# A change to a kernel

A Trainium2 kernel in raw Bass. Each change is traced through the code before it is run; then its result is given, and at the end why.

## The inputs

The reference program's inputs, by name, type and shape:

~~~text
x: float32 [64, 512, 512]
ctx_1024: float32 [64, 77, 512]
L0_xattn_Wq: float32 [512, 16, 32]
L0_xattn_Wk: float32 [512, 4, 32]
L0_xattn_Wv: float32 [512, 4, 32]
L0_xattn_Wo: float32 [32, 512]
L0_ffn_weight: float32 [512, 512]
L0_ffn_bias: float32 [512]
~~~

## The kernel

This version passes the check below. Parts that the changes do not touch are left out, as marked.

~~~python
from contextlib import ExitStack
import numpy as np
import concourse.bass as bass
from concourse import mybir
B, S, E = 64, 512, 512
CTX = 77
HEADS, GROUPS, D = 4, 4, 32
HD = HEADS * D
P = 128
EC = E // P
TPB = S // P
NP_ = B * TPB // 2
NT = B * TPB
SC = HEADS * CTX
VC = D + 2
CHUNKS = 3
CR = -(-SC // CHUNKS)
STARTS = [c * CR if (c + 1) * CR <= SC else SC - CR for c in range(CHUNKS)]
CROWS = B * CTX
CT = CROWS // P
CLAST = CROWS - CT * P
XS = 4
UN = 2 * XS
GRP = NP_ // UN
SLOTS = 16
KEPT = SLOTS
RING = SLOTS // XS
ZEROED = 7
BR = 9
KFIRST = 8
WQ_SUM, WQ_MEAN, WQ_CENTRE = 9, 14, 16
FW_SUM, FW_MEAN, FW_CUT, FW_TERN = 13, 19, 21, 22
BIAS_ROWS = 17
FW_T = FW_TERN + 4
KV_AHEAD = (20, 30)
PROJ, SCORE, VALUE, HEAD, RESID, STAT, RSTD = range(7)
EPS = 1e-5
MAGIC = float(12582912 + 0x6600)
HALF_OFFSET = 1536.0
ROPE_BASE = 10000.0
def segments():
    out = []
    for c, start in enumerate(STARTS):
        for h in range(HEADS):
            lo, hi = max(c * CR, CTX * h), min(start + CR, CTX * (h + 1))
            if lo < hi:
                out.append((c, lo - start, hi - lo, h, lo - CTX * h))
    return out
def build(nc, x, ctx_in, wq, wk, wv, wo, fw, fb, ident_d, qcos_d, qsin_d, kcos_d, ksin_d, out):
    F32, F32R = mybir.dt.float32, mybir.dt.float32r
    F16, BF16 = mybir.dt.float16, mybir.dt.bfloat16
    ALU, ACT, AX = mybir.AluOpType, mybir.ActivationFunctionType, mybir.AxisListType
    SEGS = segments()
    K_DMAS, V_DMAS = HEADS, len(SEGS)
    xv = x.rearrange("b (p t) e -> b p t e", p=P)
    ov = out.rearrange("b (p t) e -> b p t e", p=P)
    ctx_rows = ctx_in.rearrange("b s e -> (b s) e")
    stack = ExitStack()
    with stack:
        def sb(name, shape, dt=F32):
            return stack.enter_context(nc.sbuf_tensor(name, shape, dt))
        def pb(name):
            return stack.enter_context(nc.psum_tensor(name, [P, 512], F32))
        def sem(name):
            return stack.enter_context(nc.semaphore(name))
        k_scr = nc.dram_tensor("k_scr", (P, 2, CROWS), F32, kind="Internal").ap()
        v_scr = nc.dram_tensor("v_scr", (CROWS, HEADS, VC), F32, kind="Internal").ap()
        x_sb = sb("x_sb", [P, XS, TPB, E])
        with nc.sbuf_tensor("wkv_parts", [P, 2, EC, 2 * HD], F32R) as wkv_r, \
                nc.sbuf_tensor("cT_parts", [P, 2, 2, EC, P], F32R) as cT_parts:
            pass
        PARTS = 2 * EC * 2 * HD + 2 * 2 * EC * P
        x1_sb = sb("x1_sb", [P, SLOTS * TPB * E])
        xT_sb = sb("xT_sb", [P, 2, EC, P])
        q_sb = sb("q_sb", [P, 2 * HD])
        qa_sb = sb("qa_sb", [P, 2 * HD])
        qb_sb = sb("qb_sb", [P, 2 * HD])
        qT_sb = sb("qT_sb", [P, 2, 2 * P], F32R)
# ... lines 79 to 106 left out
        ones_sb = sb("ones_sb", [P, P])
# ... lines 108 to 111 left out
        wbar = sb("wbar", [P, D])
# ... lines 113 to 117 left out
        at = [PARTS]
        def early(*shape):
            n = int(np.prod(shape))
            v = x1_sb[:, at[0]:at[0] + n]
            at[0] += n
            names = "abcd"[:len(shape)]
            return v.rearrange(f"p ({' '.join(names)}) -> p {' '.join(names)}",
                               **{k: s for k, s in zip(names, shape)})
        wq_m = early(HD)
        wq_sb = early(EC, HEADS, GROUPS, D)
        wkv = early(EC, 2, HD)
        kcos = early(CT + 1, D)
        ksin = early(CT + 1, D)
        ctx_sb = early(4, E)
        cT_r = [cT_parts[:, m, :, :, :] for m in range(2)]
        ks_sb = early(2, HD)
        ka_sb = early(2, HD)
        kb_sb = early(2, HD)
        kr_sb = early(2, HD)
        kT_sb = early(2, 2, P)
        kT_r = kT_sb.bitcast(F32R)
        v_sb = early(4, HEADS, VC)
        vw_sb = early(2, HEADS, D)
        wo4 = early(E)
        woc = early(E)
        wo_m = early(1)
        wo_t = early(D)
        fbias = early(E)[0:BR, :]
        bpart16 = early(E // 2).bitcast(BF16)[0:BR, :]
        fw_sb = early(EC, E)
# ... lines 148 to 151 left out
        assert at[0] <= SLOTS * TPB * E
        qm_sb = x_sb[:, 3, :, :].rearrange("p (a b) e -> p a b e", a=2)
        q16T_sb = x_sb[:, 0, :, :].bitcast(F16).rearrange("p a (t c r) -> p (a t) c r", t=2, c=EC)
        u_sb = x_sb[:, 1, :, :]
        st_a = x_sb[:, 2, 0, 0:NT]
        bank = [pb(f"bank{n}") for n in range(8)]
        ident_in, ktable_in, qtable_in = sem("ident_in"), sem("ktable_in"), sem("qtable_in")
        wq_in, wkv_in, wo_in, fw_in, fb_in = (sem(n) for n in ("wq_in", "wkv_in", "wo_in", "fw_in", "fb_in"))
        c_in = [sem(f"c_in{n}") for n in range(4)]
        k_out = [sem(f"k_out{n}") for n in range(2)]
        v_out = [sem(f"v_out{n}") for n in range(4)]
        x_in = [sem(f"x_in{n}") for n in range(XS)]
        k_in = [sem(f"k_in{n}") for n in range(2)]
        v_in = [sem(f"v_in{n}") for n in range(2)]
        x1_out = [sem(f"x1_out{n}") for n in range(XS)]
        x1_in = [sem(f"x1_in{n}") for n in range(XS)]
        y_out = [sem(f"y_out{n}") for n in range(XS)]
        zeroed = sem("zeroed")
        prep = sem("prep")
        wo_ready, fsum_ready, fsum_done, f_tern = (
            sem(n) for n in ("wo_ready", "fsum_ready", "fsum_done", "f_tern"))
        fT_done, fT_copied = sem("fT_done"), sem("fT_copied")
        cT_done, cT_copied, kv_done, kr_ready, v_ready, v_copied, kT_done, kT_copied, kv_read = (
            sem(n) for n in ("cT_done", "cT_copied", "kv_done", "kr_ready", "v_ready", "v_copied",
                             "kT_done", "kT_copied", "kv_read"))
        k_copied, k_mul, klo_ready, qlo_ready = (sem(n) for n in ("k_copied", "k_mul", "klo_ready", "qlo_ready"))
        whi_ready, wlo_ready, clo_ready = sem("whi_ready"), sem("wlo_ready"), sem("clo_ready")
        stats_ready, rs_ready = sem("stats_ready"), sem("rs_ready")
        xT_done_t, xT_copied_t, q_done, q_copied = (
            sem(n) for n in ("xT_done_t", "xT_copied_t", "q_done", "q_copied"))
        rope_mul, qr_ready, qT_done, qT_copied = (
            sem(n) for n in ("rope_mul", "qr_ready", "qT_done", "qT_copied"))
        sc_done_t, mx_ready, sub_done_t, exp_done_t = (
# ... lines 185 to 198 left out
        def at_least(eng, s, n):
            if isinstance(n, int) and n <= 0:
                return
            eng.wait_ge(s, n)
        def steps(eng, step):
            for k in range(UN):
                step(k, k, 0)
            with eng.Fori(1, GRP) as g:
                for k in range(UN):
                    step(g * UN + k, k, g)
            for k in range(RSTD):
                step(NP_ + k, k, GRP)
        def stage(i, k, g, lag):
            if isinstance(i, int) and not 0 <= i - lag < NP_:
                return None
            return i - lag, (k - lag) % UN, g + (k - lag) // UN
        def x1_at(kj, gj, t=None):
            off = (gj % RING) * (UN * 2 * E) + kj * 2 * E
            if t is None:
                return x1_sb[:, bass.ds(off, 2 * E)]
            return x1_sb[:, bass.ds(off + t * E, E)]
        def x1_turn(g, k):
            return ((g + (B - KEPT) // XS) % RING) * (XS * TPB * E) + k * TPB * E
        def stat_of(a, j, t, back):
            return a[:, bass.ds((j - SLOTS if back else j + B - KEPT) * TPB + t, 1)]
        block = stack.enter_context(nc.Block())
        @block.sync
        def _(sp):
            sp.dma_start(ident[:, :], ident_d).then_inc(ident_in, 16)
            for n in range(4):
                sp.dma_start(ctx_sb[:, n, :], ctx_rows[P * n:P * n + P, :]).then_inc(c_in[n], 16)
                if n == 1:
                    sp.dma_start(kcos[:, 0:KFIRST, :], kcos_d[:, 0:KFIRST, :]).then_inc(ktable_in, 16)
                    sp.dma_start(ksin[:, 0:KFIRST, :], ksin_d[:, 0:KFIRST, :]).then_inc(ktable_in, 16)
            def x_load(b):
                sp.dma_start(x_sb[:, b, :, :], xv[b]).then_inc(x_in[b], 16)
            def kv_step(b, k):
                at_least(sp, sc_done_t, 4 * (b - 2) + 4)
                for h in range(HEADS):
                    sp.dma_start(k_blk[D * h:D * h + D, k % 2, :, CTX * h:CTX * h + CTX],
                                 k_scr[D * h:D * h + D, :, bass.ds(b * CTX, CTX)]).then_inc(k_in[k % 2], 16)
                at_least(sp, pv_done, 2 * (b - 2) + 2)
                for c, r, n, h, a in SEGS:
                    sp.dma_start(v_blk[r:r + n, k % 2, c, h, :], v_scr[bass.ds(b * CTX + a, n), h, :])\
                      .then_inc(v_in[k % 2], 16)
            sp.wait_ge(zeroed, ZEROED)
            wq_rows = wq.rearrange("(c p) h g d -> p c (h g d)", p=P)
            fw_rows = fw.rearrange("(c p) k -> p c k", p=P)
            for j in range(CT + 3):
                if j + 4 <= CT:
                    rows = P if j + 4 < CT else CLAST
                    sp.wait_ge(cT_done, j + 1)
                    sp.dma_start(ctx_sb[0:rows, j % 4, :], ctx_rows[(j + 4) * P:(j + 4) * P + rows, :])\
                      .then_inc(c_in[j % 4], 16)
                if 2 <= j:
                    rows = P if j - 2 < CT else CLAST
                    sp.wait_ge(klo_ready, j - 1)
                    sp.dma_start(k_scr[:, :, (j - 2) * P:(j - 2) * P + rows], kT_sb[:, j % 2, :, 0:rows])\
                      .then_inc(k_out[j % 2], 16)
                if j <= CT:
                    rows = P if j < CT else CLAST
                    sp.wait_ge(v_copied, j + 1)
                    sp.wait_ge(v_ready, j + 1)
                    sp.dma_start(v_scr[j * P:j * P + rows, :, :], v_sb[0:rows, j % 4, :, :])\
                      .then_inc(v_out[j % 4], 16)
                if j == 1:
                    sp.dma_start(kcos[:, KFIRST:CT + 1, :], kcos_d[:, KFIRST:CT + 1, :]).then_inc(ktable_in, 16)
                elif j == 2:
                    sp.dma_start(ksin[:, KFIRST:CT + 1, :], ksin_d[:, KFIRST:CT + 1, :]).then_inc(ktable_in, 16)
                elif 3 <= j < 3 + EC:
                    sp.dma_start(wq_sb[:, j - 3, :, :, :].rearrange("p h g d -> p (h g d)"), wq_rows[:, j - 3, :])\
                      .then_inc(wq_in, 16)
                elif 8 <= j < 8 + EC:
                    sp.dma_start(fw_sb[:, j - 8, :], fw_rows[:, j - 8, :]).then_inc(fw_in, 16)
                elif j == 12:
                    sp.dma_start(fbias, fb.unsqueeze(0).broadcast_to([BR, E])).then_inc(fb_in, 16)
                    sp.dma_start(qcos[:, :, :], qcos_d).then_inc(qtable_in, 16)
                    sp.dma_start(qsin[:, :, :], qsin_d).then_inc(qtable_in, 16)
                elif j in (16, 22, 28, 34):
                    x_load((j - 16) // 6)
                elif j in KV_AHEAD:
                    b = KV_AHEAD.index(j)
                    for m in range(2):
                        sp.wait_ge(k_out[m], 16)
                        sp.wait_ge(v_out[m], 16)
                    kv_step(b, b)
            sp.wait_ge(k_out[0], 16 * (CT // 2 + 1))
            sp.wait_ge(k_out[1], 16 * ((CT + 1) // 2))
            for n in range(4):
                sp.wait_ge(v_out[n], 16 * ((CT - n) // 4 + 1))
            for k in range(XS):
                sp.sem_inc(x1_out[k], 16 * RING)
            def batch_step(b, k, g, load=True, store=True):
                at_least(sp, added_t, 4 * (b - XS) + 4)
                if load:
                    sp.dma_start(x_sb[:, k, :, :].rearrange("p t e -> p (t e)"),
                                 xv[bass.ds(b, 1)].rearrange("b p t e -> p (b t e)")).then_inc(x_in[k], 16)
                if store:
                    store_x1(b - XS, k, g - 1)
            def store_x1(b, k, g):
                sp.dma_start(ov[bass.ds(b, 1)].rearrange("b p t e -> p (b t e)"),
                             x1_sb[:, bass.ds((g % RING) * (XS * TPB * E) + k * TPB * E, TPB * E)])\
                  .then_inc(x1_out[k], 16)
# ... lines 302 to 310 left out
            def result_out(g, k, b):
                sp.wait_ge(sum_done_t, (g * XS + k) * TPB + TPB)
                sp.dma_start(ov[bass.ds(b, 1)].rearrange("b p t e -> p (b t e)"),
                             x1_sb[:, bass.ds(x1_turn(g, k), TPB * E)]).then_inc(y_out[k], 16)
            def x1_back(g, k):
                sp.wait_ge(y_out[k], (g - RING) * 16 + 16)
                sp.dma_start(x1_sb[:, bass.ds(x1_turn(g, k), TPB * E)],
                             ov[bass.ds(g * XS + k - SLOTS, 1)].rearrange("b p t e -> p (b t e)"))\
                  .then_inc(x1_in[k], 16)
            for k in range(XS):
                sp.wait_ge(x1_out[k], 16 * RING + 16 * ((B - KEPT) // XS))
            LAG = 2
# ... lines 323 to 340 left out
        def _(pool):
            pool.memset(ones_sb[:, :], 1.0).then_inc(zeroed, 1)
            pool.memset(v_sb[:, :, :, D + 1:D + 2], 1.0).then_inc(zeroed, 1)
            pool.memset(k_blk[:, :, :, :], 0.0).then_inc(zeroed, 1)
            pool.memset(v_blk[:, :, :, :, :], 0.0).then_inc(zeroed, 1)
            pool.memset(mhalf[:, :], -0.5).then_inc(zeroed, 1)
            pool.memset(bones[:, :], 0.0).then_inc(zeroed, 1)
            pool.memset(brow[:, :], 0.0).then_inc(zeroed, 1)
            pool.wait_ge(zeroed, ZEROED)
            def swapped(ap):
                return ap.rearrange("p (a b) -> p a b", b=2)[:, :, ::-1]
            def ctx_step(j, n, rows=P):
                pool.wait_ge(k_copied, j + 1)
                at_least(pool, kr_ready, j - 1)
                for table, dst in ((kcos, ka_sb), (ksin, kb_sb)):
                    row = table[0:rows, bass.ds(j, 1), :]
                    pool.tensor_tensor(dst[0:rows, n, :].rearrange("p (h d) -> p h d", h=HEADS),
                                       ks_sb[0:rows, n, :].rearrange("p (h d) -> p h d", h=HEADS),
                                       row.broadcast_to([rows, HEADS, D]), ALU.mult).then_inc(k_mul, 1)
                at_least(pool, kT_done, j - 1)
                pool.wait_ge(k_mul, 2 * j + 2)
                pool.tensor_tensor(kr_sb[0:rows, n, :].rearrange("p (a b) -> p a b", b=2),
                                   ka_sb[0:rows, n, :].rearrange("p (a b) -> p a b", b=2),
                                   swapped(kb_sb[0:rows, n, :]), ALU.add).then_inc(kr_ready, 1)
            pool.wait_ge(ktable_in, 32)
            for j in range(CT + 1):
                if j == KFIRST:
                    pool.wait_ge(ktable_in, 64)
                ctx_step(j, j % 2, P if j < CT else CLAST)
            pool.wait_ge(qtable_in, 32)
            def step(i, k, g):
                proj, score, value, head, resid, stat, rstd = (stage(i, k, g, lag) for lag in range(RSTD + 1))
                if rstd:
                    j, kj, gj = rstd
                    pool.wait_ge(var_ready, j + 1)
                    pool.tensor_tensor(rs2[:, bass.ds(2 * j, 2)], ve2_sb[:, kj % 2, :], mhalf[:, :], ALU.pow)\
                        .then_inc(rs2_ready, 1)
                if head:
                    j, kj, gj = head
                    pool.wait_ge(rinv_ready, j + 1)
                    pool.tensor_tensor(pw_sb[:, :, :, :].rearrange("p t h d -> p (t h) d"),
                                       pv_sb[:, :, :, 0:D + 1].rearrange("p t h d -> p (t h) d"),
                                       rinv_sb[:, :, :].rearrange("p t h -> p (t h)").unsqueeze(2)
                                       .broadcast_to([P, 2 * HEADS, D + 1]), ALU.mult).then_inc(o_part, 1)
                    pool.wait_ge(o_part, 2 * j + 1)
                    pool.tensor_tensor(pw2_sb[:, :, :, :], pw_sb[:, :, 0:2, :], pw_sb[:, :, 2:4, :],
                                       ALU.add).then_inc(o_part, 1)
                if score:
                    j, kj, gj = score
                    pool.wait_ge(stats_ready, 2 * j + 2)
                    pool.tensor_tensor(rs_sb[:, kj, :], ve_sb[:, kj % 4, :], mhalf[:, :], ALU.pow)\
                        .then_inc(rs_ready, 1)
                if head:
                    j, kj, gj = head
                    pool.wait_ge(o_part, 2 * j + 2)
                    pool.tensor_tensor(o_sb[:, :, :], pw2_sb[:, :, 0, :], pw2_sb[:, :, 1, :],
                                       ALU.add).then_inc(o_ready, 1)
                    at_least(pool, oT_done, j)
                    pool.tensor_tensor(ost_sb[:, :, :, 0, :],
                                       pw2_sb[:, :, 0, 0:D].unsqueeze(2).broadcast_to([P, 2, 2, D]),
                                       pw2_sb[:, :, 1, 0:D].unsqueeze(2).broadcast_to([P, 2, 2, D]),
                                       ALU.add).then_inc(o_ready, 1)
                    pool.wait_ge(o_ready, 2 * j + 2)
                    pool.tensor_tensor(ost_sb[:, :, :, 1, :],
                                       o_sb[:, :, 0:D].unsqueeze(2).broadcast_to([P, 2, 2, D]),
                                       ost_sb[:, :, :, 0, :].bitcast(F32), ALU.subtract).then_inc(ost_ready, 1)
                    pool.tensor_tensor(mean1[:, bass.ds(2 * j, 2)], o_sb[:, :, D], negm[:, kj, :],
                                       ALU.subtract).then_inc(mean_ready, 1)
                if proj:
                    j, kj, gj = proj
                    at_least(pool, qT_done, j)
                    pool.wait_ge(q_copied, j + 1)
                    half = slice(2 * (kj % 2), 2 * (kj % 2) + 2)
                    for table, dst in ((qcos, qa_sb), (qsin, qb_sb)):
                        pool.tensor_tensor(dst[:, :].rearrange("p (t h d) -> p t h d", t=2, h=HEADS),
                                           q_sb[:, :].rearrange("p (t h d) -> p t h d", t=2, h=HEADS),
                                           table[:, half, :].unsqueeze(2).broadcast_to([P, 2, HEADS, D]),
                                           ALU.mult).then_inc(rope_mul, 1)
                    pool.wait_ge(rope_mul, 2 * j + 2)
                    pool.tensor_tensor(qa_sb[:, :].rearrange("p (a b) -> p a b", b=2),
                                       qa_sb[:, :].rearrange("p (a b) -> p a b", b=2),
                                       swapped(qb_sb[:, :]), ALU.add).then_inc(qr_ready, 1)
            steps(pool, step)
        @block.scalar
        def _(act):
            act.dma_start(wkv[:, :, 0, :], wk.rearrange("(c p) n -> p c n", p=P)).then_inc(wkv_in, 16)
            act.dma_start(wkv[:, :, 1, :], wv.rearrange("(c p) n -> p c n", p=P)).then_inc(wkv_in, 16)
            for n in range(4):
                act.dma_start(wo4[D * n:D * n + D, :], wo).then_inc(wo_in, 16)
            act.wait_ge(wkv_in, 32)
            act.activation(wkv_r[:, 0, :, :], wkv.rearrange("p c a n -> p c (a n)"), ACT.Copy).then_inc(whi_ready, 1)
            def ctx_step(j, m, rows=P):
                act.wait_ge(cT_done, j + 1)
                at_least(act, kv_done, j - 1)
                act.activation(cT_r[m][:, 0, :, 0:rows],
                               bank[m][:, :].rearrange("p (c r) -> p c r", c=EC)[:, :, 0:rows],
                               ACT.Copy).then_inc(cT_copied, 1)
            def ctx_late(j, n, g, rows=P):
                m = n % 2
                act.wait_ge(kv_done, j + 1)
                at_least(act, k_mul, 2 * (j - 1))
                act.activation(ks_sb[0:rows, m, :], bank[2 + m][0:rows, 0:HD], ACT.Copy).then_inc(k_copied, 1)
                at_least(act, v_out[n], 16 * g)
                act.activation(v_sb[0:rows, n, :, 0:D],
                               bank[2 + m][0:rows, HD:2 * HD].rearrange("p (h d) -> p h d", h=HEADS),
                               ACT.Copy).then_inc(v_copied, 1)
            def keys_out(j, m, g, rows=P):
                act.wait_ge(kT_done, j + 1)
                at_least(act, k_out[m], 16 * g)
                act.activation(kT_r[:, m, 0, 0:rows], bank[4 + m][:, 0:rows], ACT.Copy).then_inc(kT_copied, 1)
            ctx_step(0, 0)
            for j in range(CT + 3):
# ... lines 453 to 459 left out
                if (j - FW_T) % 3 == 0 and 0 <= o < EC:
                    act.wait_ge(fT_done, o + 1)
                    act.activation(wT[:, :, o * P:(o + 1) * P],
                                   bank[6 + o % 2][:, 0:E // 2].bitcast(F16).rearrange("p (c r) -> p c r", c=EC),
                                   ACT.Copy).then_inc(fT_copied, 1)
            def step(i, k, g):
                proj, score, value, head, resid, stat, rstd = (stage(i, k, g, lag) for lag in range(RSTD + 1))
                if head:
                    j, kj, gj = head
                    act.wait_ge(pv_done, j + 1)
                    at_least(act, o_part, 2 * j)
                    act.activation(pv_sb[:, :, :, :].rearrange("p t h d -> p (t h d)"),
                                   bank[6][:, 0:2 * HEADS * VC], ACT.Copy).then_inc(pv_copied, 1)
                if proj:
                    j, kj, gj = proj
                    for t in range(2):
                        act.wait_ge(xT_done_t, 2 * j + t + 1)
                        if t == 0:
                            at_least(act, q_done, j)
                        act.activation(xT_sb[:, t, :, :].rearrange("p c r -> p (c r)"), bank[t][:, :],
                                       ACT.Copy).then_inc(xT_copied_t, 1)
                    if isinstance(j, int) and j == 0:
                        keys_out(CT, CT % 2, CT // 2, CLAST)
                if score:
                    j, kj, gj = score
                    act.wait_ge(qT_done, j + 1)
                    if resid:
                        act.wait_ge(oT_done, resid[0] + 1)
                    at_least(act, sc_done_t, 2 * j)
                    act.activation(qT_sb[:, 0, :], bank[3][:, 0:2 * P], ACT.Copy).then_inc(qT_copied, 1)
                if resid:
                    j, kj, gj = resid
                    act.wait_ge(oT_done, j + 1)
                    at_least(act, y_done_t, 2 * j)
                    act.activation(oT_sb[:, :, :].rearrange("p t r -> p (t r)"), bank[3][:, 2 * P:4 * P],
                                   ACT.Copy).then_inc(oT_copied, 1)
                if value:
                    j, kj, gj = value
                    act.wait_ge(rs_ready, j + 1)
                    for t in range(2):
                        act.wait_ge(sub_done_t, 2 * j + t + 1)
                        act.activation(e_sb[:, kj % 2, t, :], e_sb[:, kj % 2, t, :], ACT.Exp,
                                       scale=rs_sb[:, kj, t:t + 1]).then_inc(exp_done_t, 1)
                if proj:
                    j, kj, gj = proj
                    act.wait_ge(q_done, j + 1)
                    at_least(act, rope_mul, 2 * j)
                    act.activation(q_sb[:, :], bank[2][:, 0:2 * HD], ACT.Copy).then_inc(q_copied, 1)
                if value:
                    j, kj, gj = value
                    for t in range(2):
                        act.wait_ge(pT_done_t, 2 * j + t + 1)
                        if t == 0:
                            at_least(act, pv_done, j)
                        act.activation(pT_sb[0:CR, t, :], bank[6 + t][0:CR, 0:CHUNKS * P],
                                       ACT.Copy).then_inc(pT_copied_t, 1)
                if stat:
                    j, kj, gj = stat
                    act.wait_ge(added_t, 2 * j + 2)
                    for t in range(2):
                        at_least(act, sq_done, 2 * j + t)
                        act.activation(sq_sb[:, :], x1_at(kj, gj, t), ACT.Square,
                                       accum_out=ssq[:, bass.ds(2 * j + t, 1)]).then_inc(sq_done, 1)
# ... lines 523 to 525 left out
            def quantise(g, k, back):
                j = g * XS + k
                if back:
                    act.wait_ge(x1_in[k], (g - RING) * 16 + 16)
                at_least(act, qT2_done, 2 * j - 1)
                for t in range(2):
                    act.activation(qm_sb[:, 0, t, :], x1_sb[:, bass.ds(x1_turn(g, k) + t * E, E)], ACT.Copy,
                                   bias=MAGIC, scale=stat_of(rs2, j, t, back)).then_inc(quant_01, 1)
            def scale_out(g, k, back):
                j = g * XS + k
                for t in range(TPB):
                    act.wait_ge(ffn_done_t, 4 * j + t + 1)
                    at_least(act, sum_done_t, 4 * j + t - 3)
                    act.activation(u_sb[:, t, :], bank[4 + t][:, :], ACT.Identity,
                                   bias=stat_of(mean1, j, t, back), scale=cols[:, 6:7]).then_inc(scaled_t, 1)
# ... lines 541 to 553 left out
        def _(dve):
            done = [0]
            def then(ins):
                done[0] += 1
                ins.then_inc(prep, 1)
                dve.wait_ge(prep, done[0])
            dve.wait_ge(whi_ready, 1)
            dve.tensor_tensor(wkv_r[:, 1, :, :], wkv.rearrange("p c a n -> p c (a n)"), wkv_r[:, 0, :, :].bitcast(F32),
                              ALU.subtract).then_inc(wlo_ready, 1)
            def low_ctx(j, m, rows=P):
                dve.wait_ge(cT_copied, j + 1)
                dve.tensor_tensor(cT_r[m][:, 1, :, 0:rows],
                                  bank[m][:, :].rearrange("p (c r) -> p c r", c=EC)[:, :, 0:rows],
                                  cT_r[m][:, 0, :, 0:rows].bitcast(F32), ALU.subtract).then_inc(clo_ready, 1)
            low_ctx(0, 0)
            low_ctx(1, 1)
            dve.wait_ge(wo_in, 64)
            then(dve.tensor_reduce(wo_m[:, :], wo4[:, :], AX.X, ALU.add))
            then(dve.tensor_scalar(wo_m[:, :], wo_m[:, :], 1.0 / (E * HEADS), None, ALU.mult))
            dve.wait_ge(ident_in, 16)
            dve.tensor_scalar(wo_t[0:D, 0:D], ident[0:D, 0:D], wo_m[0:D, 0:1], None, ALU.mult).then_inc(wo_ready, 1)
            then(dve.tensor_scalar(woc[:, :], wo4[:, :], 1.0 / HEADS, wo_m[:, 0:1], ALU.mult, ALU.subtract))
            then(dve.tensor_copy(wst[:, :], woc[:, :]))
            then(dve.tensor_tensor(wst[2 * D:4 * D, :], woc[2 * D:4 * D, :],
                                   wst[2 * D:4 * D, :].bitcast(F32), ALU.subtract))
            dve.wait_ge(fsum_done, 1)
            then(dve.tensor_copy(wbar[:, :], bank[6][:, 0:D]))
            def ctx_step(j, n, g, rows=P):
                dve.wait_ge(v_copied, j + 1)
                dve.tensor_tensor(vw_sb[0:rows, n % 2, :, :], v_sb[0:rows, n, :, 0:D],
                                  wbar[0:rows, :].unsqueeze(1).broadcast_to([rows, HEADS, D]),
                                  ALU.mult).then_inc(kv_read, 1)
                at_least(dve, v_out[n], 16 * g)
                dve.wait_ge(kv_read, j + 1)
                dve.tensor_reduce(v_sb[0:rows, n, :, D:D + 1].rearrange("p h a -> p (h a)"),
                                  vw_sb[0:rows, n % 2, :, :], AX.X, ALU.add).then_inc(v_ready, 1)
            def low_keys(j, n, rows=P):
                dve.wait_ge(kT_copied, j + 1)
                dve.tensor_tensor(kT_r[:, n, 1, 0:rows], bank[4 + n][:, 0:rows], kT_sb[:, n, 0, 0:rows],
                                  ALU.subtract).then_inc(klo_ready, 1)
            wq_groups = [wq_sb[:, :, :, g, :].rearrange("p c h d -> p (c h) d") for g in range(GROUPS)]
            wq_sum = wqs[:, :, :].rearrange("p c (h d) -> p (c h) d", h=HEADS)
            for j in range(CT + 3):
                if 1 <= j < CT:
                    low_ctx(j + 1, (j + 1) % 2, P if j + 1 < CT else CLAST)
                if j <= CT:
                    ctx_step(j, j % 4, j // 4, P if j < CT else CLAST)
                if 0 <= j - 2 < CT:
                    low_keys(j - 2, j % 2)
                if j == WQ_SUM:
                    dve.wait_ge(wq_in, 16 * EC)
                    then(dve.tensor_tensor(wq_sum, wq_groups[0], wq_groups[1], ALU.add))
                elif j == WQ_SUM + 1:
                    then(dve.tensor_tensor(wq_sum, wq_sum, wq_groups[2], ALU.add))
                elif j == WQ_SUM + 2:
                    dve.tensor_tensor(wq_sum, wq_sum, wq_groups[3], ALU.add).then_inc(wq_summed, 1)
                if FW_SUM <= j < FW_SUM + EC:
                    c = j - FW_SUM
                    dve.wait_ge(fw_in, 16 * EC)
                    then(dve.tensor_reduce(fsum4[:, c:c + 1], fw_sb[:, c, :], AX.X, ALU.add,
                                           apply_absolute_value=True))
                    if c == EC - 1:
                        dve.tensor_reduce(cols[:, 0:1], fsum4, AX.X, ALU.add).then_inc(fsum_ready, 1)
                if j == WQ_CENTRE:
                    dve.wait_ge(wq_mean, 1)
                    then(dve.tensor_scalar(wq_m[:, :], bank[6][:, 0:HD], 1.0 / E, None, ALU.mult))
                    dve.tensor_tensor(wqs[:, :, :], wqs[:, :, :], wq_m[:, :].unsqueeze(1).broadcast_to([P, EC, HD]),
                                      ALU.subtract).then_inc(wq_centred, 1)
                if j == BIAS_ROWS:
                    then(dve.tensor_reduce(rcol[:, 0:3], ident[0:BR, 0:BR].rearrange("p (a b) -> p a b", a=3),
# ... lines 624 to 628 left out
                elif j == BIAS_ROWS + 1:
                    dve.wait_ge(zeroed, ZEROED)
                    then(dve.tensor_scalar(brow[0:BR, :], bpart16, rcol[:, 3:4], None, ALU.mult))
                    then(dve.tensor_tensor(fbias, fbias, bpart16, ALU.subtract))
# ... lines 633 to 727 left out
            def mids(ins):
                done[0] += 1
                ins.then_inc(mid, 1)
                dve.wait_ge(mid, done[0])
# ... lines 732 to 758 left out
            def unoffset(j, m):
                dve.wait_ge(qT2_done, 2 * j + m + 1)
                at_least(dve, ffn_done_t, 4 * j + 2 * m - 2)
                dve.tensor_scalar(q16T_sb[:, 2 * m:2 * m + 2, :, :],
                                  bank[m][:, :].bitcast(F16).rearrange("p (t c r) -> p t c r", t=2, c=EC),
                                  -HALF_OFFSET, None, ALU.add).then_inc(qT2_copied, 1)
            def add(g, k, t):
                dve.wait_ge(scaled_t, (g * XS + k) * TPB + t + 1)
                x1_tile = x1_sb[:, bass.ds(x1_turn(g, k) + t * E, E)]
                dve.tensor_tensor(x1_tile, x1_tile, u_sb[:, t, :], ALU.add).then_inc(sum_done_t, 1)
            def quantise(g, k, back):
                j = g * XS + k
                if back:
                    dve.wait_ge(x1_in[k], (g - RING) * 16 + 16)
                at_least(dve, qT2_done, 2 * j)
                for t in range(2):
                    dve.tensor_scalar(qm_sb[:, 1, t, :], x1_sb[:, bass.ds(x1_turn(g, k) + (2 + t) * E, E)],
                                      stat_of(rs2, j, 2 + t, back), MAGIC, ALU.mult, ALU.add).then_inc(quant_23, 1)
            def turn(g, k, back):
                j = g * XS + k
# ... lines 779 to 794 left out
                    turn(g, k, True)
            for j in range(B - XS, B):
                turn(j // XS, j % XS, True)
        @block.tensor
        def _(pe):
            pe.wait_ge(ident_in, 16)
            def ctx_T(j, n, g, rows=P):
                pe.wait_ge(c_in[n], g * 16 + 16)
                at_least(pe, clo_ready, j - 1)
                for c in range(EC):
                    last = pe.transpose(bank[n % 2][:, c * P:c * P + rows],
                                        ctx_sb[0:rows, n, c * P:(c + 1) * P], ident[0:rows, 0:rows])
                last.then_inc(cT_done, 1)
            def ctx_kv(j, n, rows=P):
                m = n % 2
                at_least(pe, v_copied, j - 1)
                pe.wait_ge(clo_ready, j + 1)
                for n, (a, b) in enumerate(((0, 1), (1, 0), (0, 0))):
                    for c in range(EC):
                        last = pe.matmul(bank[2 + m][0:rows, 0:2 * HD], cT_r[m][:, a, c, 0:rows], wkv_r[:, b, c, :],
                                         start=n == 0 and c == 0, stop=n == 2 and c == EC - 1)
                last.then_inc(kv_done, 1)
            def ctx_kT(j, n, rows=P):
                m = n % 2
                pe.wait_ge(kr_ready, j + 1)
                at_least(pe, klo_ready, j - 1)
                pe.transpose(bank[4 + m][:, 0:rows], kr_sb[0:rows, m, :], ident[0:rows, 0:rows])\
                  .then_inc(kT_done, 1)
            ctx_T(0, 0, 0)
            ctx_T(1, 1, 0)
            for j in range(CT + 3):
                if j == 0:
                    pe.wait_ge(whi_ready, 1)
                    pe.wait_ge(wlo_ready, 1)
                if j <= CT:
                    ctx_kv(j, j % 4, P if j < CT else CLAST)
                if j == 0:
                    pe.wait_ge(zeroed, ZEROED)
                    pe.wait_ge(wo_ready, 1)
                    pe.matmul(bank[6][:, 0:D], ones_sb[0:D, :], wo_t[0:D, 0:D], start=True, stop=True)\
                      .then_inc(fsum_done, 1)
                if j + 2 <= CT:
                    ctx_T(j + 2, (j + 2) % 4, (j + 2) // 4, P if j + 2 < CT else CLAST)
                if 0 <= j - 2 < CT:
                    ctx_kT(j - 2, j % 4)
                if j == WQ_MEAN:
                    pe.wait_ge(wq_summed, 1)
                    for c in range(EC):
                        last = pe.matmul(bank[6][:, 0:HD], ones_sb[:, :], wqs[:, c, :], start=c == 0, stop=c == EC - 1)
                    last.then_inc(wq_mean, 1)
                elif j == FW_MEAN:
                    pe.wait_ge(fsum_ready, 1)
                    pe.matmul(bank[6][:, HD:HD + 1], ones_sb[:, :], cols[:, 0:1], start=True, stop=True)\
                      .then_inc(fsum_done, 1)
                o = (j - FW_T) // 3
                if (j - FW_T) % 3 == 0 and 0 <= o < EC:
# ... lines 851 to 853 left out
                    for c in range(EC):
                        last = pe.transpose(bank[6 + o % 2][:, c * P // 2:(c + 1) * P // 2].bitcast(F16),
                                            w16[:, o, c * P:(c + 1) * P], ident16[:, :])
                    last.then_inc(fT_done, 1)
            pe.wait_ge(wq_centred, 1)
            pe.wait_ge(clo_ready, CT + 1)
            def step(i, k, g):
                proj, score, value, head, resid, stat, rstd = (stage(i, k, g, lag) for lag in range(RSTD + 1))
# ... lines 862 to 967 left out
            def batch(j, more=True):
                for m in range(2):
                    for t in range(2):
                        ffn(j, 2 * m + t)
                    if more:
                        q_T(j + 1, m)
# ... lines 974 to 977 left out
def kernel(**inputs):
# ... lines 979 to 983 left out
    def tables(pos):
        ang = pos.astype(f)[..., None] * inv
        c, s = np.cos(ang), np.sin(ang)
        return (np.ascontiguousarray(np.repeat(c, 2, axis=-1), f),
                np.ascontiguousarray(np.stack([s, -s], axis=-1).reshape(*pos.shape, D), f))
    qcos, qsin = tables(np.arange(S).reshape(P, TPB))
    kcos, ksin = tables(np.arange((CT + 1) * P).reshape(CT + 1, P).T % CTX)
# ... lines 991 to 1005 left out
    aps = [nc.dram_tensor(n, a.shape, mybir.dt.from_np(a.dtype), kind="ExternalInput").ap()
           for n, a in arrays.items()]
    out = nc.dram_tensor("out_y", (B, S, E), mybir.dt.float32, kind="ExternalOutput").ap()
# ... lines 1009 to 1012 left out
~~~

## The check

Each version is built for the chip and then run in the instruction-level simulator with its race detector on. The run must end, and the outputs must be finite and agree with the reference within bounds. A version can fail by a data race, a semaphore race, a deadlock, NaN or inf, wrong values, a read of memory that it has not written, or a refusal by the build. The simulator fills memory that was never written with NaN and refuses most reads of bytes that still belong to an earlier tile.

## Change 1, to the kernel above

~~~diff
--- before.py
+++ after.py
@@ -28,11 +28,14 @@
 ZEROED = 7
 BR = 9
 KFIRST = 8
+CRING = 12
+WC = 2 * HD + HEADS
 WQ_SUM, WQ_MEAN, WQ_CENTRE = 9, 14, 16
 FW_SUM, FW_MEAN, FW_CUT, FW_TERN = 13, 19, 21, 22
 BIAS_ROWS = 17
 FW_T = FW_TERN + 4
-KV_AHEAD = (20, 30)
+KV_AHEAD = (20, 24)
+X_AHEAD = (28, 32, 35, 38)
 PROJ, SCORE, VALUE, HEAD, RESID, STAT, RSTD = range(7)
 EPS = 1e-5
 MAGIC = float(12582912 + 0x6600)
@@ -66,10 +69,10 @@
         k_scr = nc.dram_tensor("k_scr", (P, 2, CROWS), F32, kind="Internal").ap()
         v_scr = nc.dram_tensor("v_scr", (CROWS, HEADS, VC), F32, kind="Internal").ap()
         x_sb = sb("x_sb", [P, XS, TPB, E])
-        with nc.sbuf_tensor("wkv_parts", [P, 2, EC, 2 * HD], F32R) as wkv_r, \
+        with nc.sbuf_tensor("wkv_parts", [P, 2, EC, WC], F32R) as wkv_r, \
                 nc.sbuf_tensor("cT_parts", [P, 2, 2, EC, P], F32R) as cT_parts:
             pass
-        PARTS = 2 * EC * 2 * HD + 2 * 2 * EC * P
+        PARTS = 2 * EC * WC + 2 * 2 * EC * P
         x1_sb = sb("x1_sb", [P, SLOTS * TPB * E])
         xT_sb = sb("xT_sb", [P, 2, EC, P])
         q_sb = sb("q_sb", [P, 2 * HD])
@@ -128,7 +131,8 @@
         wkv = early(EC, 2, HD)
         kcos = early(CT + 1, D)
         ksin = early(CT + 1, D)
-        ctx_sb = early(4, E)
+        ctx_sb = early(CRING, E)
+        wv_raw = wkv[:, :, 1, :].rearrange("p c (h d) -> p c h d", h=HEADS)
         cT_r = [cT_parts[:, m, :, :, :] for m in range(2)]
         ks_sb = early(2, HD)
         ka_sb = early(2, HD)
@@ -137,7 +141,8 @@
         kT_sb = early(2, 2, P)
         kT_r = kT_sb.bitcast(F32R)
         v_sb = early(4, HEADS, VC)
-        vw_sb = early(2, HEADS, D)
+        wvw = early(EC, HEADS, D)
+        wvb = early(EC, HEADS)
         wo4 = early(E)
         woc = early(E)
         wo_m = early(1)
@@ -157,7 +162,7 @@
         bank = [pb(f"bank{n}") for n in range(8)]
         ident_in, ktable_in, qtable_in = sem("ident_in"), sem("ktable_in"), sem("qtable_in")
         wq_in, wkv_in, wo_in, fw_in, fb_in = (sem(n) for n in ("wq_in", "wkv_in", "wo_in", "fw_in", "fb_in"))
-        c_in = [sem(f"c_in{n}") for n in range(4)]
+        c_in = [sem(f"c_in{n}") for n in range(CRING)]
         k_out = [sem(f"k_out{n}") for n in range(2)]
         v_out = [sem(f"v_out{n}") for n in range(4)]
         x_in = [sem(f"x_in{n}") for n in range(XS)]
@@ -171,11 +176,12 @@
         wo_ready, fsum_ready, fsum_done, f_tern = (
             sem(n) for n in ("wo_ready", "fsum_ready", "fsum_done", "f_tern"))
         fT_done, fT_copied = sem("fT_done"), sem("fT_copied")
-        cT_done, cT_copied, kv_done, kr_ready, v_ready, v_copied, kT_done, kT_copied, kv_read = (
-            sem(n) for n in ("cT_done", "cT_copied", "kv_done", "kr_ready", "v_ready", "v_copied",
-                             "kT_done", "kT_copied", "kv_read"))
+        cT_done, cT_copied, kv_done, kr_ready, v_copied, kT_done, kT_copied = (
+            sem(n) for n in ("cT_done", "cT_copied", "kv_done", "kr_ready", "v_copied",
+                             "kT_done", "kT_copied"))
         k_copied, k_mul, klo_ready, qlo_ready = (sem(n) for n in ("k_copied", "k_mul", "klo_ready", "qlo_ready"))
-        whi_ready, wlo_ready, clo_ready = sem("whi_ready"), sem("wlo_ready"), sem("clo_ready")
+        whi_ready, wlo_ready, wvb_ready, clo_ready = (
+            sem(n) for n in ("whi_ready", "wlo_ready", "wvb_ready", "clo_ready"))
         stats_ready, rs_ready = sem("stats_ready"), sem("rs_ready")
         xT_done_t, xT_copied_t, q_done, q_copied = (
             sem(n) for n in ("xT_done_t", "xT_copied_t", "q_done", "q_copied"))
@@ -221,15 +227,27 @@
             return ((g + (B - KEPT) // XS) % RING) * (XS * TPB * E) + k * TPB * E
         def stat_of(a, j, t, back):
             return a[:, bass.ds((j - SLOTS if back else j + B - KEPT) * TPB + t, 1)]
+        def wv_cols(part):
+            return wkv_r[:, part, :, HD:WC].rearrange("p c (h d) -> p c h d", h=HEADS)
+        def wv_part(part):
+            return wv_cols(part)[:, :, :, 0:D]
+        def wv_mean(part):
+            return wv_cols(part)[:, :, :, D]
         block = stack.enter_context(nc.Block())
         @block.sync
         def _(sp):
             sp.dma_start(ident[:, :], ident_d).then_inc(ident_in, 16)
-            for n in range(4):
+            for n in range(CRING):
                 sp.dma_start(ctx_sb[:, n, :], ctx_rows[P * n:P * n + P, :]).then_inc(c_in[n], 16)
-                if n == 1:
+                if n == 0:
+                    sp.dma_start(wkv[:, :, 0, :], wk.rearrange("(c p) n -> p c n", p=P)).then_inc(wkv_in, 16)
+                    sp.dma_start(wkv[:, :, 1, :], wv.rearrange("(c p) n -> p c n", p=P)).then_inc(wkv_in, 16)
+                elif n == 1:
                     sp.dma_start(kcos[:, 0:KFIRST, :], kcos_d[:, 0:KFIRST, :]).then_inc(ktable_in, 16)
                     sp.dma_start(ksin[:, 0:KFIRST, :], ksin_d[:, 0:KFIRST, :]).then_inc(ktable_in, 16)
+                elif n == 5:
+                    sp.dma_start(kcos[:, KFIRST:CT + 1, :], kcos_d[:, KFIRST:CT + 1, :]).then_inc(ktable_in, 16)
+                    sp.dma_start(ksin[:, KFIRST:CT + 1, :], ksin_d[:, KFIRST:CT + 1, :]).then_inc(ktable_in, 16)
             def x_load(b):
                 sp.dma_start(x_sb[:, b, :, :], xv[b]).then_inc(x_in[b], 16)
             def kv_step(b, k):
@@ -245,11 +263,11 @@
             wq_rows = wq.rearrange("(c p) h g d -> p c (h g d)", p=P)
             fw_rows = fw.rearrange("(c p) k -> p c k", p=P)
             for j in range(CT + 3):
-                if j + 4 <= CT:
-                    rows = P if j + 4 < CT else CLAST
+                if j + CRING <= CT:
+                    rows = P if j + CRING < CT else CLAST
                     sp.wait_ge(cT_done, j + 1)
-                    sp.dma_start(ctx_sb[0:rows, j % 4, :], ctx_rows[(j + 4) * P:(j + 4) * P + rows, :])\
-                      .then_inc(c_in[j % 4], 16)
+                    sp.dma_start(ctx_sb[0:rows, j % CRING, :], ctx_rows[(j + CRING) * P:(j + CRING) * P + rows, :])\
+                      .then_inc(c_in[j % CRING], 16)
                 if 2 <= j:
                     rows = P if j - 2 < CT else CLAST
                     sp.wait_ge(klo_ready, j - 1)
@@ -258,24 +276,19 @@
                 if j <= CT:
                     rows = P if j < CT else CLAST
                     sp.wait_ge(v_copied, j + 1)
-                    sp.wait_ge(v_ready, j + 1)
                     sp.dma_start(v_scr[j * P:j * P + rows, :, :], v_sb[0:rows, j % 4, :, :])\
                       .then_inc(v_out[j % 4], 16)
-                if j == 1:
-                    sp.dma_start(kcos[:, KFIRST:CT + 1, :], kcos_d[:, KFIRST:CT + 1, :]).then_inc(ktable_in, 16)
-                elif j == 2:
-                    sp.dma_start(ksin[:, KFIRST:CT + 1, :], ksin_d[:, KFIRST:CT + 1, :]).then_inc(ktable_in, 16)
-                elif 3 <= j < 3 + EC:
-                    sp.dma_start(wq_sb[:, j - 3, :, :, :].rearrange("p h g d -> p (h g d)"), wq_rows[:, j - 3, :])\
+                if 1 <= j < 1 + EC:
+                    sp.dma_start(wq_sb[:, j - 1, :, :, :].rearrange("p h g d -> p (h g d)"), wq_rows[:, j - 1, :])\
                       .then_inc(wq_in, 16)
-                elif 8 <= j < 8 + EC:
-                    sp.dma_start(fw_sb[:, j - 8, :], fw_rows[:, j - 8, :]).then_inc(fw_in, 16)
-                elif j == 12:
+                elif 6 <= j < 6 + EC:
+                    sp.dma_start(fw_sb[:, j - 6, :], fw_rows[:, j - 6, :]).then_inc(fw_in, 16)
+                elif j == 11:
                     sp.dma_start(fbias, fb.unsqueeze(0).broadcast_to([BR, E])).then_inc(fb_in, 16)
                     sp.dma_start(qcos[:, :, :], qcos_d).then_inc(qtable_in, 16)
                     sp.dma_start(qsin[:, :, :], qsin_d).then_inc(qtable_in, 16)
-                elif j in (16, 22, 28, 34):
-                    x_load((j - 16) // 6)
+                elif j in X_AHEAD:
+                    x_load(X_AHEAD.index(j))
                 elif j in KV_AHEAD:
                     b = KV_AHEAD.index(j)
                     for m in range(2):
@@ -423,12 +436,11 @@
             steps(pool, step)
         @block.scalar
         def _(act):
-            act.dma_start(wkv[:, :, 0, :], wk.rearrange("(c p) n -> p c n", p=P)).then_inc(wkv_in, 16)
-            act.dma_start(wkv[:, :, 1, :], wv.rearrange("(c p) n -> p c n", p=P)).then_inc(wkv_in, 16)
             for n in range(4):
                 act.dma_start(wo4[D * n:D * n + D, :], wo).then_inc(wo_in, 16)
             act.wait_ge(wkv_in, 32)
-            act.activation(wkv_r[:, 0, :, :], wkv.rearrange("p c a n -> p c (a n)"), ACT.Copy).then_inc(whi_ready, 1)
+            act.activation(wkv_r[:, 0, :, 0:HD], wkv[:, :, 0, :], ACT.Copy).then_inc(whi_ready, 1)
+            act.activation(wv_part(0), wv_raw, ACT.Copy).then_inc(whi_ready, 1)
             def ctx_step(j, m, rows=P):
                 act.wait_ge(cT_done, j + 1)
                 at_least(act, kv_done, j - 1)
@@ -441,8 +453,8 @@
                 at_least(act, k_mul, 2 * (j - 1))
                 act.activation(ks_sb[0:rows, m, :], bank[2 + m][0:rows, 0:HD], ACT.Copy).then_inc(k_copied, 1)
                 at_least(act, v_out[n], 16 * g)
-                act.activation(v_sb[0:rows, n, :, 0:D],
-                               bank[2 + m][0:rows, HD:2 * HD].rearrange("p (h d) -> p h d", h=HEADS),
+                act.activation(v_sb[0:rows, n, :, 0:D + 1],
+                               bank[2 + m][0:rows, HD:WC].rearrange("p (h d) -> p h d", h=HEADS),
                                ACT.Copy).then_inc(v_copied, 1)
             def keys_out(j, m, g, rows=P):
                 act.wait_ge(kT_done, j + 1)
@@ -557,36 +569,33 @@
                 done[0] += 1
                 ins.then_inc(prep, 1)
                 dve.wait_ge(prep, done[0])
-            dve.wait_ge(whi_ready, 1)
-            dve.tensor_tensor(wkv_r[:, 1, :, :], wkv.rearrange("p c a n -> p c (a n)"), wkv_r[:, 0, :, :].bitcast(F32),
-                              ALU.subtract).then_inc(wlo_ready, 1)
             def low_ctx(j, m, rows=P):
                 dve.wait_ge(cT_copied, j + 1)
                 dve.tensor_tensor(cT_r[m][:, 1, :, 0:rows],
                                   bank[m][:, :].rearrange("p (c r) -> p c r", c=EC)[:, :, 0:rows],
                                   cT_r[m][:, 0, :, 0:rows].bitcast(F32), ALU.subtract).then_inc(clo_ready, 1)
-            low_ctx(0, 0)
-            low_ctx(1, 1)
             dve.wait_ge(wo_in, 64)
             then(dve.tensor_reduce(wo_m[:, :], wo4[:, :], AX.X, ALU.add))
             then(dve.tensor_scalar(wo_m[:, :], wo_m[:, :], 1.0 / (E * HEADS), None, ALU.mult))
             dve.wait_ge(ident_in, 16)
             dve.tensor_scalar(wo_t[0:D, 0:D], ident[0:D, 0:D], wo_m[0:D, 0:1], None, ALU.mult).then_inc(wo_ready, 1)
+            dve.wait_ge(whi_ready, 2)
+            dve.tensor_tensor(wkv_r[:, 1, :, 0:HD], wkv[:, :, 0, :], wkv_r[:, 0, :, 0:HD].bitcast(F32),
+                              ALU.subtract).then_inc(wlo_ready, 1)
+            dve.tensor_tensor(wv_part(1), wv_raw, wv_part(0).bitcast(F32), ALU.subtract).then_inc(wlo_ready, 1)
+            dve.wait_ge(fsum_done, 1)
+            then(dve.tensor_copy(wbar[:, :], bank[6][:, 0:D]))
+            then(dve.tensor_tensor(wvw, wv_raw, wbar[:, :].unsqueeze(1).unsqueeze(1).broadcast_to([P, EC, HEADS, D]),
+                                   ALU.mult))
+            then(dve.tensor_reduce(wvb, wvw, AX.X, ALU.add))
+            then(dve.tensor_copy(wv_mean(0), wvb))
+            dve.tensor_tensor(wv_mean(1), wvb, wv_mean(0).bitcast(F32), ALU.subtract).then_inc(wvb_ready, 1)
+            low_ctx(0, 0)
+            low_ctx(1, 1)
             then(dve.tensor_scalar(woc[:, :], wo4[:, :], 1.0 / HEADS, wo_m[:, 0:1], ALU.mult, ALU.subtract))
             then(dve.tensor_copy(wst[:, :], woc[:, :]))
             then(dve.tensor_tensor(wst[2 * D:4 * D, :], woc[2 * D:4 * D, :],
                                    wst[2 * D:4 * D, :].bitcast(F32), ALU.subtract))
-            dve.wait_ge(fsum_done, 1)
-            then(dve.tensor_copy(wbar[:, :], bank[6][:, 0:D]))
-            def ctx_step(j, n, g, rows=P):
-                dve.wait_ge(v_copied, j + 1)
-                dve.tensor_tensor(vw_sb[0:rows, n % 2, :, :], v_sb[0:rows, n, :, 0:D],
-                                  wbar[0:rows, :].unsqueeze(1).broadcast_to([rows, HEADS, D]),
-                                  ALU.mult).then_inc(kv_read, 1)
-                at_least(dve, v_out[n], 16 * g)
-                dve.wait_ge(kv_read, j + 1)
-                dve.tensor_reduce(v_sb[0:rows, n, :, D:D + 1].rearrange("p h a -> p (h a)"),
-                                  vw_sb[0:rows, n % 2, :, :], AX.X, ALU.add).then_inc(v_ready, 1)
             def low_keys(j, n, rows=P):
                 dve.wait_ge(kT_copied, j + 1)
                 dve.tensor_tensor(kT_r[:, n, 1, 0:rows], bank[4 + n][:, 0:rows], kT_sb[:, n, 0, 0:rows],
@@ -596,8 +605,6 @@
             for j in range(CT + 3):
                 if 1 <= j < CT:
                     low_ctx(j + 1, (j + 1) % 2, P if j + 1 < CT else CLAST)
-                if j <= CT:
-                    ctx_step(j, j % 4, j // 4, P if j < CT else CLAST)
                 if 0 <= j - 2 < CT:
                     low_keys(j - 2, j % 2)
                 if j == WQ_SUM:
@@ -798,11 +805,12 @@
         @block.tensor
         def _(pe):
             pe.wait_ge(ident_in, 16)
-            def ctx_T(j, n, g, rows=P):
-                pe.wait_ge(c_in[n], g * 16 + 16)
+            def ctx_T(j, rows=P):
+                n = j % CRING
+                pe.wait_ge(c_in[n], j // CRING * 16 + 16)
                 at_least(pe, clo_ready, j - 1)
                 for c in range(EC):
-                    last = pe.transpose(bank[n % 2][:, c * P:c * P + rows],
+                    last = pe.transpose(bank[j % 2][:, c * P:c * P + rows],
                                         ctx_sb[0:rows, n, c * P:(c + 1) * P], ident[0:rows, 0:rows])
                 last.then_inc(cT_done, 1)
             def ctx_kv(j, n, rows=P):
@@ -811,7 +819,7 @@
                 pe.wait_ge(clo_ready, j + 1)
                 for n, (a, b) in enumerate(((0, 1), (1, 0), (0, 0))):
                     for c in range(EC):
-                        last = pe.matmul(bank[2 + m][0:rows, 0:2 * HD], cT_r[m][:, a, c, 0:rows], wkv_r[:, b, c, :],
+                        last = pe.matmul(bank[2 + m][0:rows, 0:WC], cT_r[m][:, a, c, 0:rows], wkv_r[:, b, c, :],
                                          start=n == 0 and c == 0, stop=n == 2 and c == EC - 1)
                 last.then_inc(kv_done, 1)
             def ctx_kT(j, n, rows=P):
@@ -820,21 +828,19 @@
                 at_least(pe, klo_ready, j - 1)
                 pe.transpose(bank[4 + m][:, 0:rows], kr_sb[0:rows, m, :], ident[0:rows, 0:rows])\
                   .then_inc(kT_done, 1)
-            ctx_T(0, 0, 0)
-            ctx_T(1, 1, 0)
+            ctx_T(0)
+            ctx_T(1)
+            pe.wait_ge(zeroed, ZEROED)
+            pe.wait_ge(wo_ready, 1)
+            pe.matmul(bank[6][:, 0:D], ones_sb[0:D, :], wo_t[0:D, 0:D], start=True, stop=True).then_inc(fsum_done, 1)
+            pe.wait_ge(whi_ready, 2)
+            pe.wait_ge(wlo_ready, 2)
+            pe.wait_ge(wvb_ready, 1)
             for j in range(CT + 3):
-                if j == 0:
-                    pe.wait_ge(whi_ready, 1)
-                    pe.wait_ge(wlo_ready, 1)
                 if j <= CT:
                     ctx_kv(j, j % 4, P if j < CT else CLAST)
-                if j == 0:
-                    pe.wait_ge(zeroed, ZEROED)
-                    pe.wait_ge(wo_ready, 1)
-                    pe.matmul(bank[6][:, 0:D], ones_sb[0:D, :], wo_t[0:D, 0:D], start=True, stop=True)\
-                      .then_inc(fsum_done, 1)
                 if j + 2 <= CT:
-                    ctx_T(j + 2, (j + 2) % 4, (j + 2) // 4, P if j + 2 < CT else CLAST)
+                    ctx_T(j + 2, P if j + 2 < CT else CLAST)
                 if 0 <= j - 2 < CT:
                     ctx_kT(j - 2, j % 4)
                 if j == WQ_MEAN:
~~~

### Trace

1. Hunks in order. CT = 4928 // 128 = 38, CLAST = 64, WC = 260.
- Constants: `CRING = 12`, `WC`, `KV_AHEAD = (20, 24)`, `X_AHEAD`.
- `wkv_parts` widens to WC; `PARTS` follows.
- `ctx_sb` gets 12 slots; view `wv_raw`; `vw_sb` becomes `wvw`, `wvb`.
- Semaphores: 12 `c_in`; `v_ready`, `kv_read` go; `wvb_ready` is new.
- Views `wv_cols`, `wv_part`, `wv_mean` of `wkv_r`.
- SP prologue: 12 ctx loads, wk and wv loads, both table pairs on `ktable_in`.
- SP loop: ring index, `v_ready` wait removed, new trips for wq, fw, fbias, x, kv.
- ACT: two copies on `whi_ready`; the v copy takes D + 1 columns of bank 2/3.
- DVE: weight parts, `wbar`, `wvb` come early; `ctx_step` removed.
- PE: `ctx_T(j)`, matmul width 260, bank 6 matmul before the loop.

2. Space. `PARTS` = 2·4·260 + 2048 = 4128 floats (8320 and 8192 bytes), equal to the two freed tensors that `x1_sb` overlays. The early area gains 64 + 4096 + 272 floats. The printed items sum to about 20,600 of 32,768 floats. Lines 148 to 151 are left out, so the total cannot be formed. The semaphore count grows by 7.

3. Does the ctx ring overwrite a tile before it is read? Tile j + 12 goes to slot j % 12 after `sp.wait_ge(cT_done, j + 1)`, which marks tile j transposed. Trip 0 loads tile 12 into slot 0; trip 26 loads tile 38 into slot 2 with 64 rows. PE waits `j // CRING * 16 + 16`: tile 12 needs `c_in[0]` 32, tile 38 needs `c_in[2]` 64, met by tiles 2, 14, 26, 38. A slot's next load follows the transpose of the previous tile, so one set of increments meets each wait. With 4 even, `bank[j % 2]` is the old `bank[n % 2]`, n = j % 4.

4. Weight layout. Columns 128:260 of `wkv_r` split into 4 heads of 33. Part 0 is written by ACT (0:HD and `wv_part(0)`) and DVE (`wv_mean(0)`); part 1 by three DVE subtracts. All 260 columns have a writer. `wkv_in` 32 is the full count of two DMAs. DVE reads `wkv` behind `whi_ready` 2, which ACT raises after `wkv_in`. The `then` chain orders `wbar`, `wvw`, `wvb`, `wv_mean(0)`. PE waits `whi_ready` 2, `wlo_ready` 2 and `wvb_ready` 1 before `ctx_kv`. The output has 260 fp32 columns, inside one bank. Column D per head is the sum of ctx·wv·wbar, as before. One open point: `dve.tensor_reduce(wvb, wvw, ...)` and the strided F32R output `wv_mean(0)` are new operands, and the Trainium skill does not say anything against or for them.

5. Is the new start-up order a cycle? DVE raises `wo_ready` after `wo_in` and `ident_in`. PE runs `ctx_T(0)`, `ctx_T(1)`, whose `clo_ready` waits are ≤ 0, then the bank 6 matmul, raising `fsum_done`. DVE then builds `wvb_ready` and runs `low_ctx(0, 0)`, which needs `cT_copied` 1 from ACT's `ctx_step(0, 0)`, dependent on `cT_done` 1 and, before it, on `wkv_in` 32. Every wait is reachable. Bank 6 is read by DVE behind `fsum_done` and rewritten at WQ_MEAN, after PE's `wvb_ready` wait.

6. Removed `ctx_step` on DVE took the waits `v_copied`, `v_out[n]`, `kv_read`. Column D of `v_sb` is now written by ACT behind `at_least(act, v_out[n], 16 * g)`, and SP reads it behind `v_copied`. Column D + 1 is the pool memset, behind `sp.wait_ge(zeroed, ZEROED)`. Banks 2 and 3 keep PE's `at_least(pe, v_copied, j - 1)`. DVE never read those banks in the removed block.

7. `ktable_in`. Pair A loads rows 0:8 of `kcos`, `ksin`; pair B loads rows 8:39; each DMA does `.then_inc(ktable_in, 16)`. Pool does `pool.wait_ge(ktable_in, 32)`, reads rows 0 to 7, and waits for 64 at j = 8. Can 32 be reached by increments of pair B?
- Before the change, `ksin` of pair B was issued at SP trip 2, after `sp.wait_ge(klo_ready, 1)`, which depends on `kr_ready` and so on pool having passed the wait. `kcos` of pair B was issued at trip 1, after `v_copied` 2. ACT's loop lines 453 to 459 are left out; the printed `at_least(act, k_mul, 2 * (j - 1))` is a no-op for j = 1, so it does not order that one DMA after pool's wait.
- After the change, pair A is issued at n = 1 and pair B at n = 5 of the prologue. Between them stand only `dma_start` lines for ctx tiles 2 to 5, with no `wait_ge` at all. The first SP wait is `zeroed`, after the loop.
- All four DMAs can therefore be in flight together, with no edge from pool's wait to the issue of pair B. The Trainium skill, "DMA: Bandwidth & Descriptors", states that completion is not in order per issuing engine, and that with two DMAs in flight on one semaphore a later DMA's engine completions can fill the count before the earlier one has landed.
- So 32 can be A + A, or parts of A and B. The wait is met by different increments, and rows 0:8 may not have landed when `ctx_step(0)` on pool reads them. The wait for 64 is the full count and is sound.

8. `KV_AHEAD`. At trips 20 and 24, SP waits `k_out[m]` 16 and `v_out[m]` 16 for m = 0, 1. Batch 0 needs rows 0:77, tile 0; batch 1 needs rows 77:154, tiles 0 and 1, the first increments of those semaphores. Later stores on each are chained through ACT's `k_out` and `v_out` waits, as at the old trips 20 and 30. The waits in `kv_step` are ≤ 0 for b = 0, 1; `k_blk`, `v_blk` are zeroed behind `zeroed`. Trips 20, 24, 28, 32, 35, 38 collide with no other `elif` branch and lie below 41.

9. Other moved loads. wq at trips 1 to 4, fw at 6 to 9, fbias and q tables at 11 are each waited at full count (64, 64, 32 in print; the `fb_in` wait is left out). DVE waits `wq_in` at its trip 9 and `fw_in` at 13, later than the SP trips that issue them. `x_load` at 38 feeds the PE `step`, partly left out; SP trip 38 needs `klo_ready` 37 and `v_copied` 39, both produced in the context loop, before any x is required.

10. Weighing. Ring, layout, start-up order and the removed block close on quoted waits. The fault found is in step 7: a partial wait of 32 on a semaphore with four unordered DMAs, present on every schedule because no wait separates the pairs. It lies at the very start of the run. A stale read of `kcos` would be its consequence, and comes after the wait. The lesser risks are a build refusal of the operands in step 4, and the unresolved ordering of the old trip 1 load. The forecast is a semaphore race on `ktable_in`.

Verdict before the run: it fails with a semaphore race (chance of passing: 17 in 100).

### Result

The version failed with a semaphore race.

~~~text
SemaphoreRace: Pool (I-1192) waits for semaphore $101 ktable_in >= 32, which can be met by SP (I-57) (incremented it to 16), SP (I-58) (incremented it to 32) and also by SP (I-63) (incremented it to 48), SP (I-64) (incremented it to 64): on hardware the wait may pass after either.
~~~

## Trying a fix

Step 7 found this fault. Pool's wait for `ktable_in` >= 32 is I-1192; I-57 and I-58 are pair A, rows 0:8. I-63 and I-64 are pair B, issued at `n == 5` with no edge from that wait. A repair must keep pair B's increments out of pair A's count.

~~~diff
--- before.py
+++ after.py
@@ -162,4 +162,5 @@
         bank = [pb(f"bank{n}") for n in range(8)]
         ident_in, ktable_in, qtable_in = sem("ident_in"), sem("ktable_in"), sem("qtable_in")
+        ktable_late = sem("ktable_late")
         wq_in, wkv_in, wo_in, fw_in, fb_in = (sem(n) for n in ("wq_in", "wkv_in", "wo_in", "fw_in", "fb_in"))
         c_in = [sem(f"c_in{n}") for n in range(CRING)]
@@ -247,6 +248,6 @@
                     sp.dma_start(ksin[:, 0:KFIRST, :], ksin_d[:, 0:KFIRST, :]).then_inc(ktable_in, 16)
                 elif n == 5:
-                    sp.dma_start(kcos[:, KFIRST:CT + 1, :], kcos_d[:, KFIRST:CT + 1, :]).then_inc(ktable_in, 16)
-                    sp.dma_start(ksin[:, KFIRST:CT + 1, :], ksin_d[:, KFIRST:CT + 1, :]).then_inc(ktable_in, 16)
+                    sp.dma_start(kcos[:, KFIRST:CT + 1, :], kcos_d[:, KFIRST:CT + 1, :]).then_inc(ktable_late, 16)
+                    sp.dma_start(ksin[:, KFIRST:CT + 1, :], ksin_d[:, KFIRST:CT + 1, :]).then_inc(ktable_late, 16)
             def x_load(b):
                 sp.dma_start(x_sb[:, b, :, :], xv[b]).then_inc(x_in[b], 16)
@@ -379,5 +380,5 @@
             for j in range(CT + 1):
                 if j == KFIRST:
-                    pool.wait_ge(ktable_in, 64)
+                    pool.wait_ge(ktable_late, 32)
                 ctx_step(j, j % 2, P if j < CT else CLAST)
             pool.wait_ge(qtable_in, 32)
~~~

Each table semaphore now receives two increments of 16 and is awaited at 32, its full count, so neither wait can pass on the other pair. Both pairs stay in the prologue, and no new edge can close a cycle. One more semaphore is allocated, whose total rests partly on left-out lines. The first fault may also have hidden a race around the new `wv_mean` columns, but the printed waits there are ordered, so a pass is expected. Chance of passing: 86 in 100.

The patched version passed the check.

The pass confirms that `ktable_late` cures the fault; the patched version was not run on a chip. It adds no wait between the two DMA pairs and keeps both in the prologue, at the cost of one semaphore. "A repair must keep pair B's increments out" is too strong: waiting for all 64 before the first `ctx_step` would also be sound, though it gives up the split.

## Why change 1 failed

Where a wait counts DMAs' increments, as here, a further DMA's increment that it does not count is safe only if it is ordered after that wait, or after the increments the wait counted; the Trainium skill, "DMA: Bandwidth & Descriptors", says issue order gives neither. Before the change, the `klo_ready` wait of trip 2 protected the late `ksin` load. A chip could be harmed too: that page reports stale reads from this pattern, measured on trn2.

The trace in hindsight. The forecast was right, and step 7 decided it.

Step 2 has two false numbers, neither bearing on the verdict. "gains 64 + 4096 + 272 floats": `PARTS` goes from 4096 to 4128, so the first term is 32. "about 20,600": the printed items sum to 22,449 floats.

The patched version keeps the `wvb` reduce and the strided `wv_mean(0)` output, so its pass settles step 4's doubt of a build refusal. Step 7's doubt about the old trip 1 `kcos` load was not followed up. Steps 2, 7 and 9 met left-out lines.

To carry over. When a change issues a DMA earlier, check every wait on its semaphore that is below the full count: the added DMA must be ordered after that wait or after the increments it counts; otherwise give it a semaphore of its own, or raise that wait to the full count.
